# A change to a kernel

A Trainium2 kernel in raw Bass. Each change is traced through the code before it is run; then its result is given, and at the end why.

## The inputs

From the reference program:

~~~python
kernel_name = 'mk_decoder_postln_d1_seqx_r8_2ddfc9'
~~~

The reference program's inputs, by name, type and shape:

~~~text
x: float32 [16, 128, 256]
ctx_2048: float32 [16, 128, 256]
mask_Bx1xSxS_fk0: float32 [16, 1, 128, 128]
L0_attn_Wqkv: float32 [768, 256]
L0_attn_bqkv: float32 [768]
L0_attn_Wo: float32 [256, 256]
L0_attn_bo: float32 [256]
L0_xattn_Wq: float32 [256, 256]
L0_xattn_Wk: float32 [256, 256]
L0_xattn_Wv: float32 [256, 256]
L0_xattn_Wo: float32 [256, 256]
L0_xattn_gate: float32 [1, 32, 1, 1]
L0_ffn_wq: float32 [256, 2048]
L0_ffn_bq: float32 [2048]
L0_ffn_wk: float32 [256, 2048]
L0_ffn_bk: float32 [2048]
L0_ffn_wv: float32 [256, 2048]
L0_ffn_bv: float32 [2048]
L0_ffn_wo: float32 [2048, 256]
L0_ffn_bo: float32 [256]
L0_ffn_ln1_w: float32 [256]
L0_ffn_ln1_b: float32 [256]
L0_ffn_ln2_w: float32 [256]
L0_ffn_ln2_b: float32 [256]
L0_ffn_w_gate: float32 [256, 4]
L0_ffn_we1: float32 [4, 256, 256]
L0_ffn_be1: float32 [4, 256]
L0_ffn_we2: float32 [4, 256, 256]
L0_ffn_be2: float32 [4, 256]
~~~

## The kernel

This version passes the check below. Parts that the changes do not touch are left out, as marked.

~~~python
from contextlib import ExitStack
import numpy as np
import concourse.bass as bass
from concourse import mybir
F32 = mybir.dt.float32
F32R = mybir.dt.float32r
BF16 = mybir.dt.bfloat16
ALU = mybir.AluOpType
ACT = mybir.ActivationFunctionType
AX = mybir.AxisListType
EPS = 1e-5
VIA = {False: lambda t, i: False, True: lambda t, i: False}
FMAX = 3.4028234663852886e38
NB, S, D = 16, 128, 256
PAIRS_Q = [0, 0, 0, 1, 1, 2]
PAIRS_K = [0, 1, 2, 0, 1, 0]
class Lane:
    def __init__(self):
        self.todo, self.cur, self.rest = [], None, 0
    def busy(self):
        return self.cur is not None or len(self.todo) > 0
    def tick(self, force=False):
        self.rest -= 1
        if self.rest > 0 and not force:
            return
        while self.cur is not None or self.todo:
            if self.cur is None:
                self.cur = self.todo.pop(0)()
            r = next(self.cur, 0)
            if r:
                self.rest = r
                return
            self.cur = None
class Prog:
    def __init__(self, nc, ctx):
        self.nc, self.ctx = nc, ctx
        self.q = {e: [] for e in ("pe", "dve", "act", "pool", "sp")}
        self.sems, self.count, self.seen = {}, {}, {}
    def sem(self, name):
        if name not in self.sems:
            self.sems[name] = self.ctx.enter_context(self.nc.semaphore(name))
            self.count[name] = 0
        return self.sems[name]
    def wait(self, eng, toks):
        for t in toks:
            if t is None:
                continue
            name, v = t
            if self.seen.get((eng, name), 0) < v:
                self.seen[(eng, name)] = v
                s = self.sem(name)
                self.q[eng].append(lambda e, s=s, v=v: e.wait_ge(s, v))
    def op(self, eng, fn, waits=(), inc=None, by=1):
        self.wait(eng, waits)
        if inc is None:
            self.q[eng].append(fn)
            return None
        s = self.sem(inc)
        self.count[inc] += by
        self.q[eng].append(lambda e: fn(e).then_inc(s, by))
        return (inc, self.count[inc])
    def dma(self, out, in_, waits, inc, eng="sp"):
        return self.op(eng, lambda e: e.dma_start(out, in_), waits, inc, 16)
    def emit(self):
        with self.nc.Block() as block:
            def run(name):
                def body(e):
                    for f in self.q[name]:
                        f(e)
                return body
            block.sync(run("sp"))
            block.gpsimd(run("pool"))
            block.scalar(run("act"))
            block.vector(run("dve"))
            block.tensor(run("pe"))
def mm3(P, out, lh, ll, rh, rl, waits, start, stop, inc=None, skip=False):
    tok = None
    for n, (a, b) in enumerate(((lh, rh), (lh, rl), (ll, rh))):
        tok = P.op("pe", lambda e, a=a, b=b, n=n: e.matmul(
            out, a, b, start=start and n == 0, stop=stop and n == 2, skip_group_check=skip),
            waits if n == 0 else (), inc if n == 2 else None)
    return tok
def program(nc, I, out, phases=4, nchunks=8):
    ctx = ExitStack()
    P = Prog(nc, ctx)
    def sb(name, shape, dt=F32, st=ctx):
        return st.enter_context(nc.sbuf_tensor(name, shape, dt))
    bank = [ctx.enter_context(nc.psum_tensor(f"bank{k}", [128, 512], F32)) for k in range(8)]
    free = [() for _ in range(8)]
    X = sb("X", [128, NB, D])
# ... lines 91 to 97 left out
    ve = sb("ve", [128, 8])
    rstd = sb("rstd", [128, 8])
    loads = [P.dma(ident[:, :], I["c_ident"], (), "ld_c"),
             P.dma(causal[:, :], I["c_causal"], (), "ld_c"),
             P.dma(causalT[:, :], I["c_causalT"], (), "ld_c")]
    t_c = loads[-1]
    xv = I["x"].rearrange("b p d -> p b d")
    t_x = [P.dma(X[:, 2 * c:2 * c + 2, :], xv[:, 2 * c:2 * c + 2, :], (), f"ld_x{c}") for c in range(8)]
    t_idb = P.op("dve", lambda e: e.tensor_copy(identb[:, :], ident[:, :]), [t_c], "k_dve")
    t_half = P.op("dve", lambda e: e.memset(mhalf[:, :], -0.5), (), "k_dve")
    xdone = {b: (t_x[b // 2],) for b in range(NB)}
    ln_n = [0]
    ln_free = [() for _ in range(8)]
    z_free = [()]
    def layernorm(src, srcw, dst, dstw, name):
        k = ln_n[0] % 8
        ln_n[0] += 1
        t = P.op("dve", lambda e: e.bn_stats(stat[:, k, :], src), [*srcw, *ln_free[k]], "ln_dve")
        t = P.op("dve", lambda e: e.bn_aggr(mv[:, k, :], stat[:, k, :]), [t], "ln_dve")
        t = P.op("dve", lambda e: e.tensor_scalar(ve[:, k:k + 1], mv[:, k, 1:2], EPS, None, ALU.add), [t], "ln_dve")
        t = P.op("pool", lambda e: e.tensor_tensor(rstd[:, k:k + 1], ve[:, k:k + 1], mhalf[:, 0:1], ALU.pow),
                 [t, t_half], "ln_pool")
        def last():
            t2 = P.op("dve", lambda e: e.tensor_scalar(dst, src, mv[:, k, 0:1], rstd[:, k:k + 1],
                                                       ALU.subtract, ALU.mult), [t, *dstw], name)
            ln_free[k] = (t2,)
            return t2
        return last
    st_ab = ExitStack()
    STK = sb("stk", [128, 320, 128], BF16, st_ab)
    VPOOL = sb("vpool", [128, 256, 32], F32, st_ab)
    XTh_ = [sb(f"XTh{i}", [128, 2, 256], F32R, st_ab) for i in range(2)]
    XTl_ = [sb(f"XTl{i}", [128, 2, 256], F32R, st_ab) for i in range(2)]
    ab = sb("ab", [128, 2, 256], F32, st_ab)
    tt = sb("tt", [128, 4, 256], F32, st_ab)
    y = sb("y", [128, 2, 256], F32, st_ab)
    z = sb("z", [128, D], F32, st_ab)
    PB = [sb(f"PB{i}", [128, 3, 2, 256], BF16, st_ab) for i in range(2)]
    PT = [sb(f"PT{i}", [128, 512], F32, st_ab) for i in range(3)]
    R = sb("R", [128, 256], F32, st_ab)
    ON = sb("ON", [128, 256], F32, st_ab)
    OS = sb("OS", [128, 256], F32, st_ab)
    OTh = sb("OTh", [128, 256], F32R, st_ab)
    OTl = sb("OTl", [128, 256], F32R, st_ab)
    sc = {"ab": (), "pb": [(), ()], "npb": 0, "y": (), "tt": (), "bank7": False, "ab_held": False}
    xt_free = [(), ()]
    pt_free = [() for _ in range(3)]
    smallf = {"R": (), "ON": (), "OT": (), "XB": ()}
    ahead_lane, split_lane, end_lane, shift_lane, init_lane = Lane(), Lane(), Lane(), Lane(), Lane()
    lanes = (ahead_lane, split_lane, end_lane, shift_lane, init_lane)
    xnext = {}
    pv_done = {}
    B_STACK = [(i + 3) % 5 for i in range(5)]
    B_VP = [("s", 0, 160), ("a", 0, 192), ("s", 1, 224), ("a", 1, 128), ("s", 2, 96), ("a", 2, 0), ("s", 3, 32), ("a", 3, 64)]
    def drain(which):
        while any(l.busy() for l in which):
            for l in which:
                l.tick(True)
    def small_layer(L, nd, nh, adapter, st):
        nI = nh // 8
        w = 32 // nI
        half = nd // 2
        NQ = 32 if adapter else 16
        KR = 128 if adapter else 99
        KS_ = 128 if adapter else 96
        kinds = ("s", "a") if adapter else ("s",)
        U = (2 if adapter else 1) * 2 * nI
        UU = 2 * nI
        NBUF = 5 if adapter else 10
        NVP = 4 if adapter else 10
        CH = 2
        NCH = nchunks
        nkt = 3 if adapter else 2
        tens = ("q", "k", "a")[:nkt]
        def s_(n, shape, dt=F32):
            return sb(L + "_" + n, shape, dt, st)
        Wh = s_("Wh", [128, 2, 1024], F32R)
        Wl = s_("Wl", [128, 2, 1024], F32R)
        if adapter:
            tabs = s_("tabs", [128, 3, 128])
        else:
            tabs = VPOOL[:, 224:248, :].rearrange("p (t a) b -> p t (a b)", t=6)
        if adapter:
            QS = [STK[:, 64 * j:64 * j + 32, :] for j in B_STACK]
            KS = [STK[:, 64 * j + 32:64 * j + 48, :] for j in B_STACK]
            AS = [STK[:, 64 * j + 48:64 * j + 64, :] for j in B_STACK]
            VP = {k: [None] * NVP for k in kinds}
            for k, i, o in B_VP:
                VP[k][i] = VPOOL[:, o:o + 32, :]
            Wst = [VPOOL[:, 160 + 32 * n:192 + 32 * n, :].rearrange("p a b -> p (a b)") for n in range(2)]
        else:
            QS = [STK[:, 32 * i:32 * i + 16, :] for i in range(NBUF)]
            KS = [STK[:, 32 * i + 16:32 * i + 32, :] for i in range(NBUF)]
            VP = {"s": [VPOOL[:, 16 * i:16 * i + 16, :] for i in range(NVP)]}
            AS = None
# ... lines 193 to 200 left out
        if adapter:
            CX = s_("CX", [128, 2, 256])
            MK = [s_(f"MK{i}", [128, 2, 128]) for i in range(2)]
            MT = [s_(f"MT{i}", [128, 2, 128]) for i in range(2)]
# ... lines 205 to 209 left out
        RW = {k: 3 * nd + (6 if adapter and k == "q" else 0) for k in tens}
        DR = {k: [nc.dram_tensor(f"{L}dr{k}{i}", [2, RW[k] * nh * 128], BF16, kind="Internal").ap()
                  for i in range(2)] for k in tens}
        DS = [nc.dram_tensor(f"{L}ds{i}", [len(kinds), 3 * nh, 128], BF16, kind="Internal").ap() for i in range(2)]
# ... lines 214 to 223 left out
        def split_weights():
            for n in range(2):
                ns = slice(n * 1024, n * 1024 + 1024)
                twh = P.op("act", lambda e, n=n, ns=ns: e.activation(Whf[:, ns], Wst[n], ACT.Copy), [tw], "w_act")
                twl = P.op("dve", lambda e, n=n, ns=ns: e.tensor_tensor(Wlf[:, ns], Wst[n], Whf[:, ns].bitcast(F32), ALU.subtract),
                           [twh], "w_dve")
            wtok[:] = [twh, twl]
            if adapter:
                wtok.append(P.op("act", lambda e: e.activation(tg[:, :], gt[:, :], ACT.Tanh), [tw_g], "w_act"))
# ... lines 233 to 252 left out
        def from_a(bufs):
            out_ = []
            for p in bufs:
                last = [b for b in range(2 * nchunks) if b % 10 == p]
                if last:
                    if ("A", "s", last[-1]) not in pv_done:
                        return None
                    out_.append(pv_done[("A", "s", last[-1])])
            return out_ + [wtok_a[1]]
        def init_stack(i):
            p = 2 * B_STACK[i]
            while from_a((p, p + 1)) is None:
                yield 1
            fr = from_a((p, p + 1))
            ts = [P.op("pool", lambda e, T=T: e.memset(T, 0.0), fr, "z_pool") for T in (QS[i], KS[i], AS[i])]
            yield 1
            for T, r in ((KS, 48), (AS, 51)):
                for g in (0, 64):
                    t_ones[i] = P.dma(T[i][g + r:g + r + 3, :, :], ot[0:3, :], [ts[-1]], f"ld_o{i}")
            for k in tens:
                stack_free[(k, i)] = (ts[-1],)
        def init_vp(k, i, o):
            bufs = (o // 16, o // 16 + 1) if o < 160 else ()
            while from_a(bufs) is None or (o == 224 and ("A", 2 * nchunks - 1) not in xnext):
                yield 1
            more = (*a_last["bo"], *a_last["tabs"]) if o == 224 else ()
            vp_free[(k, i)] = (P.op("pool", lambda e: e.memset(VP[k][i], 0.0), [wtok[1], *more, *from_a(bufs)], "z_pool"),)
            yield 1
# ... lines 281 to 284 left out
        def dr_sem(k, i):
            if not adapter:
                return f"dr_{k}{i}"
            p = 2 * B_STACK[i]
            return {"q": f"dr_q{p}", "k": f"dr_k{p}", "a": f"dr_q{p + 1}"}[k]
        st_ready = {}
        cx_free = [()]
        mk_free = [() for _ in range(2)]
        mask_used = {}
        v_ready, m_ready, mt_ready, c_ready = {}, {}, {}, {}
        def load_small(c):
            i = c % 2
            c_ready[c] = P.dma(CX[:, :, :], I["ctx"].rearrange("b p d -> p b d")[:, 2 * c:2 * c + 2, :],
                               cx_free[0], "ld_cx")
        def load_mask(c):
            i = c % 2
            m_ready[c] = P.dma(MK[i][:, :, :], I["mask"].rearrange("b o p k -> p (b o) k")[:, 2 * c:2 * c + 2, :],
                               mk_free[i], f"ld_mk{i}")
        def pieces(c):
            out_ = []
            i2 = c % 2
            g = 6
            xt, xt_last, t_mk = {}, {}, {}
            def transpose_in(n):
                for b in range(2):
                    src = CX[:, b, :] if n else X[:, 2 * c + b, :]
                    sw = (c_ready[c],) if n else xdone[2 * c + b]
                    for t in range(2):
                        tk = P.op("pe", lambda e, t=t, src=src, b=b: e.transpose(
                            bank[g][:, t * 256 + b * 128:t * 256 + b * 128 + 128], src[:, t * 128:t * 128 + 128], ident[:, :]),
                            [*sw, *free[g], t_c], "xt_pe" if (b, t) == (1, 1) else None)
                if n:
                    cx_free[0] = (tk,)
                    if c + 1 < NCH:
                        load_small(c + 1)
                gh = XTh[n][:, :, :].rearrange("p a b -> p (a b)")
                gl = XTl[n][:, :, :].rearrange("p a b -> p (a b)")
                yield 1
                t1 = P.op("act", lambda e: e.activation(gh, bank[g][:, :], ACT.Copy), [tk, *xt_free[n]], "xt_act")
                yield 1
                t2 = P.op("dve", lambda e: e.tensor_tensor(gl, bank[g][:, :], gh.bitcast(F32), ALU.subtract),
                          [t1, *xt_free[n]], "xt_dve")
                free[g] = (t2,)
                xt[n] = (t1, t2)
                yield 1
            def masks():
                while c >= 2 and c - 2 not in mask_used:
                    yield 1
                for b in range(2):
                    tk = P.op("pe", lambda e, b=b: e.transpose(bank[g][:, b * 128:b * 128 + 128], MK[i2][:, b, :], ident[:, :]),
                              [t_mk[0], *free[g], t_c], "mt_pe" if b else None)
                yield 1
                t1 = P.op("act", lambda e: e.activation(MT[i2][:, :, :].rearrange("p a b -> p (a b)"), bank[g][:, 0:256], ACT.Copy),
                          [tk, *mask_used.get(c - 2, ())], "mt_act")
                free[g] = (t1,)
                mt_ready[c] = (t1, t_mk[0])
            def clamp():
                mkf = MK[i2][:, :, :].rearrange("p a b -> p (a b)")
                t_mk[0] = P.op("dve", lambda e: e.tensor_scalar(mkf, mkf, -FMAX, None, ALU.max), [m_ready[c]], "mk_dve")
                yield 1
            def project(ti):
                k = tens[ti]
                n = 1 if ti == 2 else 0
                col0 = 0 if ti == 0 else 256
                for hf in range(2):
                    for t in range(2):
                        cs = slice(col0 + hf * 128, col0 + hf * 128 + 128)
                        tk = mm3(P, bank[g][:, hf * 256:hf * 256 + 256], Wh[:, t, cs], Wl[:, t, cs],
                                 XTh[n][:, t, :], XTl[n][:, t, :], [*wtok, *xt[n], *free[g]],
                                 t == 0, t == 1, "pj_pe" if (hf, t) == (1, 1) else None)
                    yield 1
                while sc["ab_held"]:
                    yield 1
                sc["ab_held"] = True
                tev = []
                for hf in range(2):
                    if adapter:
                        f = lambda e, hf=hf: e.activation(ab[:, hf, :], bank[g][:, hf * 256:hf * 256 + 256], ACT.Copy,
                                                          scale=1.0 if ti else float(1.0 / np.sqrt(8.0)))
                    else:
                        f = lambda e, hf=hf: e.activation(ab[:, hf, :], bank[g][:, hf * 256:hf * 256 + 256], ACT.Identity,
                                                          bias=bcol[:, 2 * ti + hf:2 * ti + hf + 1])
                    tev.append(P.op("act", f, [tk, *sc["ab"]] + ([] if adapter else [tw_b]), "ab_act"))
                free[g] = (tev[-1],)
                split_lane.todo.append(lambda: split(ti, k, tev[1]))
                yield 2
            def split(ti, k, te):
                pb = sc["npb"] % 2
                sc["npb"] += 1
                if ti == 2:
                    src, e2 = ab, te
                else:
                    src = y
                    v3 = lambda a: a.rearrange("p (b s) -> p b s", b=2)
                    tc = 0 if ti == 0 or adapter else 3
                    v4 = lambda a: a.rearrange("p f (b s) -> p (f b) s", b=2)
                    cosb = tabs[:, tc, :].unsqueeze(1).to_broadcast([128, 4, 128])
                    for hf in range(2):
                        sinb = tabs[:, tc + 1 + hf, :].unsqueeze(1).to_broadcast([128, 2, 128])
                        p1 = P.op("pool", lambda e, hf=hf, sinb=sinb: e.tensor_tensor(
                            v3(tt[:, hf, :]), v3(ab[:, 1 - hf, :]), sinb, ALU.mult), [te, *sc["tt"], tw_t], "rp_pool")
                    d1 = P.op("dve", lambda e: e.tensor_tensor(v4(tt[:, 2:4, :]), v4(ab[:, :, :]), cosb, ALU.mult),
                              [te, *sc["tt"], tw_t], "rp_dve")
                    sc["ab"] = (p1, d1)
                    if not adapter:
                        a_last["tabs"] = (p1, d1)
                    sc["ab_held"] = False
                    e2 = P.op("pool", lambda e: e.tensor_tensor(y[:, :, :], tt[:, 2:4, :], tt[:, 0:2, :], ALU.add),
                              [d1, p1, *sc["y"]], "rp_pool")
                    sc["tt"] = (e2,)
                    yield 2
                h1 = P.op("act", lambda e: e.activation(PB[pb][:, 0, :, :], src[:, :, :], ACT.Copy),
                          [e2, *sc["pb"][pb]], "sp_act")
                h2 = P.op("pool", lambda e: e.tensor_tensor(y[:, :, :], src[:, :, :], PB[pb][:, 0, :, :], ALU.subtract),
                          [h1, *sc["y"]], "sp_pool")
                if ti == 2:
                    sc["ab"] = (h2,)
                    sc["ab_held"] = False
                yield 2
                h3 = P.op("act", lambda e: e.activation(PB[pb][:, 1, :, :], y[:, :, :], ACT.Copy), [h2], "sp_act")
                h4 = P.op("pool", lambda e: e.tensor_tensor(PB[pb][:, 2, :, :], y[:, :, :], PB[pb][:, 1, :, :], ALU.subtract),
                          [h3], "sp_pool")
                sc["y"] = (h4,)
                yield 1
                dr = DR[k][i2]
                wv = dr[:, 0:3 * nd * nh * 128].rearrange("b (a p t) -> b p a t", a=6, p=128)
                for b in range(2):
                    twr = P.dma(wv[b], PB[pb][:, :, :, b * 128:b * 128 + 128].rearrange("p a f t -> p (a f) t"),
                                [h4], f"dw_{k}{i2}")
                sc["pb"][pb] = (twr,)
                yield 2
                rows = dr.rearrange("b (r c) -> b r c", c=nh * 128)
                for b in range(2):
                    i3 = (2 * c + b) % NBUF
                    while (k, i3) not in stack_free:
                        yield 1
                    fr = stack_free.pop((k, i3))
                    T = {"q": QS, "k": KS, "a": AS}[k][i3]
# ... lines 423 to 436 left out
            def values(n, b):
                k = kinds[n]
                bi = (2 * c + b) % NVP
                while (k, bi) not in vp_free:
                    yield 1
                fr = vp_free.pop((k, bi))
                for t in range(2):
                    xs = slice(b * 128, b * 128 + 128)
                    tk = mm3(P, bank[g][:, 0:256], XTh[n][:, t, xs], XTl[n][:, t, xs], Wh[:, t, 512:768], Wl[:, t, 512:768],
                             [*xt[n], *wtok, *free[g]], t == 0, t == 1, "v_pe" if t else None)
                if b:
                    xt_free[n] = (tk,)
                yield 1
                vv = VP[k][bi][:, :, :].rearrange("p (g i) x -> p g i x", i=nI)
                src = bank[g][:, 0:256].rearrange("p (g i x) -> p g i x", i=nI, x=nd)
                for i in range(nI):
                    t1 = P.op("act", lambda e, i=i: e.activation(vv[:, :, i, w * i:w * i + w], src[:, :, i, :], ACT.Copy),
                              [tk, *fr], "v_act")
                free[g] = (t1,)
                v_ready[(k, 2 * c + b)] = t1
                yield 2
            if adapter:
                out_ += [lambda: transpose_in(1)]
            out_ += [lambda: transpose_in(0), lambda: project(0), lambda: project(1)]
            if adapter:
                out_ += [lambda: project(2), clamp, masks]
            for n in range(nkt - 1):
                for b in range(2):
                    out_.append(lambda n=n, b=b: values(n, b))
            return out_
        s_red, pv_last, shift_ready, o_done = {}, {}, {}, {}
        nmf = [(), ()]
        nmT_free = [(), ()]
        nmb_free = [()]
        def unit_of(u):
            b, r = divmod(u, U)
            kd, r = divmod(r, UU)
            t, i = divmod(r, nI)
            return b, kd, t, i, [(nh // 2) * t + nI * j + i for j in range(4)]
        def kst(kd):
            return (KS, AS)[kd] if adapter else KS
        def max_unit(u):
            b, kd, t, i, hs = unit_of(u)
            c, bb = divmod(b, 2)
            i3 = b % NBUF
            ts = slice(0, 128)
            kb = u % 2
            wt = [st_ready[("q", b)], st_ready[("a" if kd else "k", b)], t_ones[i3], *free[kb]]
            for j, h in enumerate(hs):
                tk = P.op("pe", lambda e, j=j, h=h: e.matmul(
                    bank[kb][:, j * 128:j * 128 + 128], QS[i3][0:KS_, h, ts], kst(kd)[i3][0:KS_, h % 16, ts],
                    start=True, stop=True), wt, "s_pe" if j == 3 else None)
            while nmf[b % 2] is None:
                shift_lane.tick(True)
            m = nm[b % 2]
            dst = m[:, kd, t, i, :]
            if kd == 0:
                mk = MK[c % 2][:, bb, :] if adapter else causal[:, :]
                mw = mt_ready[c] if adapter else (t_c,)
                for j in range(4):
                    sl = bank[kb][:, j * 128:j * 128 + 128]
                    tr = P.op("dve", lambda e, j=j, sl=sl: e.tensor_tensor_reduce(
                        out=sl, in0=sl, in1=mk, scale=-1.0, scalar=FMAX, op0=ALU.add, op1=ALU.min,
                        accum_out=dst[:, j:j + 1]), [tk, *mw, *nmf[b % 2]], "m_dve" if j == 3 else None)
            else:
                tr = P.op("dve", lambda e: e.tensor_reduce(dst, bank[kb][:, :].rearrange("p (a b) -> p a b", a=4),
                                                           AX.X, ALU.max, negate=True), [tk, *nmf[b % 2]], "m_dve")
            free[kb] = (tr,)
            if b % 2 == 1 and u % U == UU - 1:
                mk_free[c % 2] = (tr,)
            if u % U == U - 1:
                nmf[b % 2] = None
                shift_lane.todo.append(lambda: shift(b, tr))
        def shift(b, tr):
            c, bb = divmod(b, 2)
            i3 = b % NBUF
            nk = len(kinds)
            W_ = nk * nh
            src = nm[b % 2][:, :, :, :, :]
            t1 = None
            for kd in range(nk):
                for t in range(2):
                    o = t * (nh // 2)
                    t1 = P.op("dve", lambda e, kd=kd, t=t, o=o: e.tensor_copy(
                        nr[:, kd, o:o + nh // 2].rearrange("p (j i) -> p i j", j=4), src[:, kd, t, :, :]),
                        [tr, *nmb_free[0]], "sh_dve")
            nmf[b % 2] = (t1,)
            t2 = P.op("dve", lambda e: e.tensor_copy(nmb[:, :, 0, :], nr[:, :, :]), [t1, *nmb_free[0]], "sh_dve")
            t3 = P.op("dve", lambda e: e.tensor_tensor(nb[:, :, :], nr[:, :, :], nmb[:, :, 0, :], ALU.subtract), [t2], "sh_dve")
            t4 = P.op("dve", lambda e: e.tensor_copy(nmb[:, :, 1, :], nb[:, :, :]), [t3], "sh_dve")
            t5 = P.op("dve", lambda e: e.tensor_tensor(nmb[:, :, 2, :], nb[:, :, :], nmb[:, :, 1, :], ALU.subtract), [t4], "sh_dve")
            yield 2
            while sc["bank7"]:
                yield 1
            sc["bank7"] = True
            g = 7
            gv = bank[g][:, :].bitcast(BF16)
            for kd in range(nk):
                tk = P.op("pe", lambda e, kd=kd: e.transpose(gv[0:3 * nh, kd * 128:kd * 128 + 128],
                                                             nmb[:, kd, :, :].rearrange("p a b -> p (a b)"), identb[:, :]),
                          [t5, t_idb, *free[g]], "sh_pe" if kd == nk - 1 else None)
            nmb_free[0] = (tk,)
            yield 1
            nT = nmT[b % 2]
            ta = P.op("act", lambda e: e.activation(nT[:, :, :].rearrange("p a b -> p (a b)"), gv[0:3 * nh, 0:nk * 128], ACT.Copy),
                      [tk, *nmT_free[b % 2]], "sh_act")
            free[g] = (ta,)
            sc["bank7"] = False
            ds = DS[b % 2]
            td = P.dma(ds.rearrange("k p t -> p k t"), nT[:, :, :], [ta], f"ds{L}{b % 2}")
            nmT_free[b % 2] = (td,)
            yield 1
            dv = ds.rearrange("k (p h) t -> (k p) h t", p=3)
            for hg in range(2 if adapter else 1):
                row = 64 * hg + 48 if adapter else 96
                td = P.dma(QS[i3][row:row + 3 * nk, 16 * hg:16 * hg + 16, :], dv[:, 16 * hg:16 * hg + 16, :], [td],
                           f"dsh{L}{b % 2}")
            shift_ready[b] = td
        def via_pool(t, i):
            return VIA[adapter](t, i)
        def main_unit(u):
            b, kd, t, i, hs = unit_of(u)
            c, bb = divmod(b, 2)
            i3 = b % NBUF
            ts = slice(0, 128)
            kb = 2 + u % 2
            for j, h in enumerate(hs):
                tk = P.op("pe", lambda e, j=j, h=h: e.matmul(
                    bank[kb][:, j * 128:j * 128 + 128], kst(kd)[i3][0:KR, h % 16, ts], QS[i3][0:KR, h, ts],
                    start=True, stop=True), [shift_ready[b], t_ones[i3], *free[kb]], "t_pe" if j == 3 else None)
            pi = u % 3
            if kd == 0:
                mk = (MT[c % 2][:, bb, :] if adapter else causalT[:, :]).unsqueeze(1).to_broadcast([128, 4, 128])
                v4 = lambda a: a.rearrange("p (a b) -> p a b", a=4)
                mw = mt_ready[c] if adapter else (t_c,)
                if via_pool(t, i):
                    tm = P.op("act", lambda e: e.activation(PT[pi][:, :], bank[kb][:, :], ACT.Copy), [tk, *pt_free[pi]], "mt_act")
                    free[kb] = (tm,)
                    tm = P.op("pool", lambda e: e.tensor_tensor(v4(PT[pi][:, :]), v4(PT[pi][:, :]), mk, ALU.add),
                              [tm, *mw], "mt_pool")
                    return pi, tm
                tm = P.op("dve", lambda e: e.tensor_tensor(v4(PT[pi][:, :]), v4(bank[kb][:, :]), mk, ALU.add),
                          [tk, *pt_free[pi], *mw], "mt_dve")
                free[kb] = (tm,)
                te = P.op("act", lambda e: e.activation(PT[pi][:, :], PT[pi][:, :], ACT.Exp), [tm], "e_act")
            else:
                te = P.op("act", lambda e: e.activation(PT[pi][:, :], bank[kb][:, :], ACT.Exp), [tk, *pt_free[pi]], "e_act")
                free[kb] = (te,)
            return te
        def late_exp(pi, tm):
            return P.op("act", lambda e: e.activation(PT[pi][:, :], PT[pi][:, :], ACT.Exp), [tm], "e_act")
        def pv_unit(u, te):
            b, kd, t, i, hs = unit_of(u)
            ob = 4 + (b * len(kinds) + kd) % 2
            k = kinds[kd]
            bi = b % NVP
            first = (t, i) == (0, 0)
            last = (t, i) == (1, nI - 1)
            wt = [te, v_ready[(k, b)], t_one, *free[ob]]
            pi = u % 3
            for den in range(2):
                for j, h in enumerate(hs):
                    lw = ones[:, i, :] if den else VP[k][bi][:, h, :]
                    cs = den * 256 + t * 128
                    tk = P.op("pe", lambda e, j=j, lw=lw, cs=cs, den=den: e.matmul(
                        bank[ob][32 * j:32 * j + 32, cs:cs + 128], lw, PT[pi][:, j * 128:j * 128 + 128],
                        start=first and den == 0, stop=last and den == 1, skip_group_check=True),
                        wt, "pv_pe" if (den, j) == (1, 3) else None)
            pt_free[pi] = (tk,)
# ... lines 606 to 615 left out
        def normalise(b, kd, ob, tk):
            dst = ON if kd or not adapter else OS
            for t in range(2):
                sl = slice(t * 128, t * 128 + 128)
                t1 = P.op("dve", lambda e, t=t, sl=sl: e.reciprocal(R[:, sl], bank[ob][:, 256 + t * 128:384 + t * 128]),
                          [tk, *smallf["R"]], "n_dve")
                yield 1
            if adapter and kd:
                for t in range(2):
                    sl = slice(t * 128, t * 128 + 128)
                    t2 = P.op("dve", lambda e, t=t, sl=sl: e.scalar_tensor_tensor(
                        out=ON[:, sl], in0=bank[ob][:, sl], scalar=tg[:, t:t + 1], in1=R[:, sl],
                        op0=ALU.mult, op1=ALU.mult), [t1, wtok[2], *smallf["ON"]], "n_dve")
            else:
                t2 = P.op("dve", lambda e: e.tensor_tensor(dst[:, :], bank[ob][:, 0:256], R[:, :], ALU.mult),
                          [t1, *smallf["ON"], *smallf["XB"]], "n_dve")
            free[ob] = (t2,)
            smallf["R"] = (t2,)
            if adapter and kd == 0:
                yield 1
                return
            if adapter:
                t2 = P.op("pool", lambda e: e.tensor_tensor(ON[:, :], ON[:, :], OS[:, :], ALU.add), [t2], "n_pool")
                yield 1
                t3 = P.op("act", lambda e: e.activation(OTh[:, :], ON[:, :], ACT.Copy), [t2, *smallf["OT"]], "n_act")
                t4 = P.op("pool", lambda e: e.tensor_tensor(OTl[:, :], ON[:, :], OTh[:, :].bitcast(F32), ALU.subtract),
                          [t3, *smallf["OT"]], "n_pool")
            else:
                for t in range(2):
                    sl = slice(t * 128, t * 128 + 128)
                    t3 = P.op("act", lambda e, t=t, sl=sl: e.activation(OTh[:, sl], ON[:, sl], ACT.Identity,
                                                                        bias=bcol[:, 4 + t:5 + t]),
                              [t2, *smallf["OT"]], "n_act")
                for t in range(2):
                    sl = slice(t * 128, t * 128 + 128)
                    t4 = P.op("dve", lambda e, t=t, sl=sl: e.scalar_tensor_tensor(
                        out=OTl[:, sl], in0=ON[:, sl], scalar=bcol[:, 4 + t:5 + t], in1=OTh[:, sl].bitcast(F32),
                        op0=ALU.add, op1=ALU.subtract), [t3, *smallf["OT"]], "n_dve")
            smallf["ON"] = (t3, t4)
            if adapter:
                resid = X[:, b, :]
                rw = xdone[b]
            else:
                resid = OS[:, :]
                rw = (P.op("pool", lambda e: e.tensor_tensor(OS[:, :], X[:, b, :], bo, ALU.add),
                           [*xdone[b], tw_bo, *smallf["XB"]], "xb_pool"),)
                a_last["bo"] = rw
            yield 2 if adapter else 5
            toks = (t3, t4)
            while sc["bank7"]:
                yield 1
            sc["bank7"] = True
            g = 7
            for t in range(2):
                sl = slice(t * 128, t * 128 + 128)
                tk = mm3(P, bank[g][:, 0:256], OTh[:, sl], OTl[:, sl], Wh[:, t, 768:1024], Wl[:, t, 768:1024],
                         [*toks, *free[g]], t == 0, t == 1, "wo_pe" if t else None)
            smallf["OT"] = (tk,)
            yield 1
            tz_ = P.op("dve", lambda e: e.tensor_tensor(z[:, :], bank[g][:, 0:256], resid, ALU.add),
                       [tk, *rw, *z_free[0]], "z_dve")
            free[g] = (tz_,)
            sc["bank7"] = False
            smallf["XB"] = (tz_,)
            fin = layernorm(z[:, :], (tz_,), X[:, b, :], (), "ln_dve")
            yield 1
            tx = fin()
            z_free[0] = (tx,)
            xdone[b] = (tx,)
            xnext[(L, b)] = True
            if adapter:
                saved[b] = P.dma(x2d[b], X[:, b, :], [tx], f"sv{b // 4}")
        NU = NCH * 2 * U
        LAG = U + (10 if adapter else 8)
        ahead = 1 if adapter else 2
        if adapter:
            load_small(0)
            for c in range(min(2, NCH)):
                load_mask(c)
        else:
            for c in range(min(ahead, NCH)):
                ahead_lane.todo += pieces(c)
            drain(lanes)
        delay = 6 if adapter else 0
        pend = {}
        def force():
            for l in lanes:
                l.tick(True)
        def step(s):
            r = s % (2 * U)
            if s < NU and r == delay and s // (2 * U) + ahead < NCH:
                ahead_lane.todo += pieces(s // (2 * U) + ahead)
            if s < NU:
                b, kd = s // U, s % U // UU
                while ("q", b) not in st_ready or ("ak"[kd == 0], b) not in st_ready or (adapter and b // 2 not in mt_ready):
                    force()
                max_unit(s)
            shift_lane.tick()
            end_lane.tick()
            ahead_lane.tick()
            split_lane.tick()
            v = s - LAG
            if 0 <= v < NU:
                while v // U not in shift_ready:
                    shift_lane.tick(True)
                    end_lane.tick(True)
                pend[v] = main_unit(v)
            if isinstance(pend.get(v - 1, ("",))[0], int):
                pend[v - 1] = late_exp(*pend[v - 1])
            end_lane.tick()
            ahead_lane.tick()
            split_lane.tick()
            if 0 <= v - 2 < NU:
                b, kd = (v - 2) // U, (v - 2) % U // UU
                while (kinds[kd], b) not in v_ready or free[4 + (b * len(kinds) + kd) % 2] is None:
                    force()
                pv_unit(v - 2, pend.pop(v - 2))
            shift_lane.tick()
# ... lines 734 to 739 left out
            if adapter and s < NU:
                if r == 0 and 2 <= c < NCH:
                    load_mask(c)
        return dict(step=step, n=NU, steps=NU + LAG + 3, pieces=pieces, split_weights=split_weights, wtok=wtok,
                    init=init_q if adapter else None)
    x2d = nc.dram_tensor("x2", [NB, 128, 256], F32, kind="Internal").ap()
    saved = {}
    layer_free, wtok_a, a_last = [], [], {}
    LA = small_layer("A", 16, 16, False, st_ab)
    wtok_a.extend(LA["wtok"])
    LB = small_layer("B", 8, 32, True, st_ab) if phases >= 2 else None
# ... lines 751 to 792 left out
    def norm(b):
        fins[b] = layernorm(src[:, c * n + b, :], xdone[c * n + b], XN[:, b, :], xn_free[b], "xn_dve")
    def norm2(b):
        tn[b] = fins[b]()
# ... lines 797 to 820 left out
def big_attention(P, nc, I, st, st2, sb, bank, free, X, xdone, ident, causal, t_c, layernorm, layer_free, x2d, saved, nb):
    L = "C"
    enter = tuple(layer_free)
    def s_(n, shape, dt=F32):
        return sb(L + "_" + n, shape, dt, st)
    def k_(n, shape, dt=F32):
        return sb(L + "_" + n, shape, dt, st2)
    W = 2048
    Wh = [k_(f"Wh{i}", [128, W], F32R) for i in range(2)]
    Wl = [k_(f"Wl{i}", [128, W], F32R) for i in range(2)]
    XN = k_("XN", [128, 4, 256])
    XF = k_("XF", [128, 2, 512])
# ... lines 833 to 843 left out
    QK = [s_(f"QK{i}", [128, 2, 512]) for i in range(3)]
    V = [s_(f"V{i}", [128, 4, 256]) for i in range(2)]
    Pt = [s_(f"P{i}", [128, 512]) for i in range(2)]
    PT = s_("PT", [128, 512])
# ... lines 848 to 861 left out
    def load_half(src, n, dst, sem, waits):
        return P.dma(dst, src[:, n * 1024:n * 1024 + 1024], waits, sem)
    def split_half(i, n, src, waits):
        ns = slice(n * 1024, n * 1024 + 1024)
        a = P.op("act", lambda e: e.activation(Wh[i][:, ns], src, ACT.Copy), waits, "w_act")
        b = P.op("dve", lambda e: e.tensor_tensor(Wl[i][:, ns], src, Wh[i][:, ns].bitcast(F32), ALU.subtract), [a], "w_dve")
        wt.setdefault(i, ())
        wt[i] += (a, b)
        return b
    gs = [0]
    def gb():
        gs[0] ^= 1
        g = 6 + gs[0]
        def fr(t=None):
            if t is None:
                return free[g]
            free[g] = (t,)
        return g, fr
# ... lines 880 to 892 left out
    def prepare(c):
        return normed_transposed(P, L, c, 4, X, xdone, wcol, t_w, XN, xn_free, XF, XTh[0], XTl[0],
                                 lambda: (*xt_free[0], *xf_free[0]), bank, gb, ident, t_c, layernorm)
# ... lines 896 to 937 left out
    def scores(u):
        qi, kb, qk = u % 2, u % 2, u % 3
        for b in range(4):
            bs = slice(b * 128, b * 128 + 128)
            tk = P.op("pe", lambda e, bs=bs: e.matmul(bank[kb][:, bs], QK[qk][:, 0, bs], QK[qk][:, 1, bs],
                                                      start=True, stop=True),
                      [ready[(u, 0)], ready[(u, 1)], *free[kb]], "s_pe" if b == 3 else None)
        qk_free[qk] = (tk,)
        for b in range(4):
            sl = bank[kb][:, b * 128:b * 128 + 128]
            tr = P.op("dve", lambda e, b=b, sl=sl: e.tensor_tensor_reduce(
                out=sl, in0=sl, in1=causal[:, :], scale=-1.0, scalar=FMAX, op0=ALU.add, op1=ALU.min,
                accum_out=nm[qi][:, b:b + 1]), [tk, *nmf[qi]], "m_dve" if b == 3 else None)
        return tr
    def exps(u, tr):
        qi = kb = u % 2
        for b in range(4):
            bs = slice(b * 128, b * 128 + 128)
            te = P.op("act", lambda e, b=b, bs=bs: e.activation(Pt[qi][:, bs], bank[kb][:, bs], ACT.Exp, scale=-1.0,
                                                                bias=nm[qi][:, b:b + 1], accum_out=sm[qi][:, b:b + 1]),
                      [tr, *p_free[qi], *smf[qi]], "e_act" if b == 3 else None)
        free[kb] = (te,)
        nmf[qi] = (te,)
        return te
    def soft(u, te):
        qi = u % 2
        td = P.op("dve", lambda e: e.reciprocal(rc[qi][:, :], sm[qi][:, :]), [te, *smf[qi]], "r_dve")
        tp = P.op("pool", lambda e: e.tensor_tensor(
            Pt[qi][:, :].rearrange("p (a b) -> p a b", a=4), Pt[qi][:, :].rearrange("p (a b) -> p a b", a=4),
            rc[qi][:, :].unsqueeze(2).to_broadcast([128, 4, 128]), ALU.mult), [td], "r_pool")
        smf[qi] = (tp,)
        return tp
    def turn(u, tp):
        qi = u % 2
        for b in range(4):
            bs = slice(b * 128, b * 128 + 128)
            tk = P.op("pe", lambda e, bs=bs: e.transpose(bank[2][:, bs], Pt[qi][:, bs], ident[:, :]),
                      [tp, t_c, *free[2]], "t_pe" if b == 3 else None)
        p_free[qi] = (tk,)
        ta = P.op("act", lambda e: e.activation(PT[:, :], bank[2][:, :], ACT.Copy), [tk, *pt_free[0]], "pt_act")
        free[2] = (ta,)
        return ta
    def pv(u, c, ta):
        hp, hh = divmod(u % 16, 2)
        h = 2 * hp + hh
        for b in range(4):
            bs = slice(b * 128, b * 128 + 128)
            tk = P.op("pe", lambda e, b=b, bs=bs: e.matmul(bank[3][:, bs], V[hp % 2][:, b, hh * 128:hh * 128 + 128],
                                                           PT[:, bs], start=True, stop=True),
                      [ta, ready[("v", c, hp, 0)], ready[("v", c, hp, 1)], *free[3]], "pv_pe" if b == 3 else None)
        pt_free[0] = (tk,)
# ... lines 989 to 997 left out
    def outp(u, toks):
        hp, hh = divmod(u % 16, 2)
        cs = slice(1536 + hh * 256, 1536 + hh * 256 + 256)
        for b in range(4):
            yb = 4 + b // 2
            bs = slice(b * 128, b * 128 + 128)
            for n, (x_, w_) in enumerate(((OTh, Wh), (OTh, Wl), (OTl, Wh))):
                tk = P.op("pe", lambda e, b=b, n=n, x_=x_, w_=w_, yb=yb, bs=bs: e.matmul(
                    bank[yb][:, (b % 2) * 256:(b % 2) * 256 + 256], x_[:, bs], w_[hp][:, cs],
                    start=(u % 16 == 0 and b % 2 == 0 and n == 0), stop=(u % 16 == 15 and b % 2 == 1 and n == 2),
                    skip_group_check=True), [*toks, *wt[hp], *free[yb]], "y_pe" if (b, n) == (3, 2) else None)
        ot_free[0] = (tk,)
        return tk
    def residual(c, tk):
        for b in range(4):
            yb = 4 + b // 2
            bi = 4 * c + b
            t1 = P.op("dve", lambda e, b=b, yb=yb, bi=bi: e.tensor_tensor(
                X[:, bi, :], bank[yb][:, (b % 2) * 256:(b % 2) * 256 + 256], X[:, bi, :], ALU.add),
                [tk, *xdone[bi], saved[bi]], "x_dve")
            free[yb] = (t1,)
            t2 = P.op("pool", lambda e, bi=bi: e.tensor_tensor(X[:, bi, :], X[:, bi, :], bo[:, :], ALU.add),
                      [t1, t_bo], "x_pool")
            xdone[bi] = (t2,)
# ... lines 1022 to 1031 left out
    NU = 16 * nch
    te, tp, ta, to, w_last = {}, {}, {}, {}, {}
# ... lines 1034 to 1042 left out
    for u in range(NU + 3):
# ... lines 1044 to 1074 left out
        if c + 1 < nch:
# ... lines 1076 to 1079 left out
            if r == 13:
                xt_free[0] = (tlast,)
                while steps:
                    steps.pop(0)()
        elif c + 1 == nch:
# ... lines 1085 to 1102 left out
            if r == 13:
                xt_free[0] = (tlast,)
                while dsteps:
                    dsteps.pop(0)()
    layer_free.clear()
    layer_free.extend([tk, *xdone[nb - 1], *[t for k in range(8) for t in free[k]]])
    return dict(Wh=Wh[:2], Wl=Wl[:2], XN=XN, XF=XF, XTh=XTh[0], XTl=XTl[0], wcol=wcol2, t_w=t_w2, xt=dxt, wt=(*wt[0], *wt[1]))
def experts(P, nc, I, st, sb, bank, free, X, xdone, ident, causal, t_c, layernorm, layer_free, x2d, saved, nb, ov, kept):
    L = "D"
    enter = tuple(layer_free)
    def s_(n, shape, dt=F32):
        return sb(L + "_" + n, shape, dt, st)
# ... lines 1115 to 1119 left out
    XN = kept["XN"]
    XF = [kept["XF"], s_("XF1", [128, 2, 512])]
    XTh = [kept["XTh"], s_("XTh1", [128, 2, 512], F32R)]
    XTl = [kept["XTl"], s_("XTl1", [128, 2, 512], F32R)]
    G = [s_(f"G{i}", [128, 512]) for i in range(2)]
    HH = [s_(f"HH{i}", [128, 8, 512], F32R) for i in range(2)]
    HL = [s_(f"HL{i}", [128, 8, 512], F32R) for i in range(2)]
# ... lines 1127 to 1147 left out
    def gb():
        gs[0] = (gs[0] + 1) % 4
        g = 4 + gs[0]
        def fr(t=None):
            if t is None:
                return free[g]
            free[g] = (t,)
        return g, fr
# ... lines 1156 to 1164 left out
    def load_x2(c):
        x2t[c] = P.dma(X2[c % 2][:, :, :], x2d[4 * c:4 * c + 4].rearrange("b p d -> p b d"),
                       [*[saved[4 * c + b] for b in range(4)], *x2_free[c % 2]], f"ld_x2{c % 2}")
    def prepare(c):
        return normed_transposed(P, L, c, 4, X, xdone, wcol, t_w, XN, xn_free, XF[c % 2], XTh[c % 2], XTl[c % 2],
                                 lambda: xt_free[c % 2], bank, gb, ident, t_c, layernorm)
    def gate(c, xt):
# ... lines 1172 to 1178 left out
        D_ = lambda fn, w: P.op("dve", fn, w, "g_dve")
# ... lines 1180 to 1210 left out
        e_, it = divmod(m, 2)
# ... lines 1212 to 1224 left out
    def combine(c, b, hd, tcomb):
# ... lines 1226 to 1229 left out
        for e_ in range(4):
            kb = e_
            for it in range(2):
                m = e_ * 2 + it
                cs = slice(m * 256, m * 256 + 256)
                tk = mm3(P, bank[kb][:, 0:256], HH[i][:, m, bs], HL[i][:, m, bs], W2h[:, cs], W2l[:, cs],
                         [*hd[m], *wt, *free[kb]], it == 0, it == 1, "o_pe" if it else None)
            t1 = P.op("dve", lambda e, e_=e_, kb=kb: e.tensor_tensor(tb[e_ % 2][:, :], bank[kb][:, 0:256], b2[:, e_, :], ALU.add),
                      [tk, t_b2, *yf[yi]] + ([] if e_ < 2 else [tprev[e_ % 2]]), "o_dve")
            free[kb] = (t1,)
            in1 = X2[i][:, b, :] if e_ == 0 else y[yi][:, :]
            t2 = P.op("dve", lambda e, e_=e_, in1=in1: e.scalar_tensor_tensor(
# ... lines 1242 to 1247 left out
        def last():
            t = fin()
            yf[yi] = (t,)
            P.dma(ov[:, bi, :], X[:, bi, :], [t], "st_o")
# ... lines 1252 to 1288 left out
def tables():
# ... lines 1290 to 1295 left out
    def tab(theta, pos, nh, scale):
        ang = (pos[None, :] * theta[:, None]).astype(f)
        ang = np.repeat(ang, nh, axis=0)
        co, si = np.cos(ang), np.sin(ang)
        sc = f(scale)
        return np.stack([co * sc, -si * sc, si * sc, co, -si, si], axis=1).astype(f)
    bf = mybir.dt.np(BF16)
    c["c_zero"] = np.zeros((6, 4096), bf)
# ... lines 1304 to 1311 left out
    si[64:] *= -1
    sc = f(1.0 / np.sqrt(128.0))
    c["Ctabs"] = np.stack([co * sc, si * sc, co, si], axis=1).astype(f)
    return c
def rows_ktile(w):
    return np.ascontiguousarray(w.reshape(2, 128, -1).transpose(1, 0, 2).reshape(128, -1))
def halves(nd, nh):
    return np.array([h * nd + f * (nd // 2) + d for f in range(2) for d in range(nd // 2) for h in range(nh)])
def layouts(a):
    f = {}
    pA, pB = halves(16, 16), halves(8, 32)
    W = np.asarray(a["L0_attn_Wqkv"]).T
# ... lines 1324 to 1354 left out
def kernel(**inputs):
    import concourse.bacc as bacc
    from concourse.bass_utils import run_bass_kernel_spmd as run
    nc = bacc.Bacc("TRN2", target_bir_lowering=False, num_devices=1)
    arrays = {**tables(), **layouts(inputs)}
    I = {k: nc.dram_tensor("in_" + k, v.shape, mybir.dt.from_np(v.dtype), kind="ExternalInput").ap()
         for k, v in arrays.items()}
    out = nc.dram_tensor("out_0", (NB, S, D), F32, kind="ExternalOutput").ap()
    program(nc, I, out)
    r = run(nc, [{"in_" + k: v for k, v in arrays.items()}], core_ids=[0])
    return r.results[0]["out_0"]
~~~

## The check

Each version is built for the chip and then run in the instruction-level simulator with its race detector on. The run must end, and the outputs must be finite and agree with the reference within bounds. A version can fail by a data race, a semaphore race, a deadlock, NaN or inf, wrong values, a read of memory that it has not written, or a refusal by the build. The simulator fills memory that was never written with NaN and refuses most reads of bytes that still belong to an earlier tile.

## Change 1, to the kernel above

~~~diff
--- before.py
+++ after.py
@@ -9,6 +9,7 @@
 ACT = mybir.ActivationFunctionType
 AX = mybir.AxisListType
 EPS = 1e-5
+M1, M2 = 2, 2
 VIA = {False: lambda t, i: False, True: lambda t, i: False}
 FMAX = 3.4028234663852886e38
 NB, S, D = 16, 128, 256
@@ -139,7 +140,7 @@
     OS = sb("OS", [128, 256], F32, st_ab)
     OTh = sb("OTh", [128, 256], F32R, st_ab)
     OTl = sb("OTl", [128, 256], F32R, st_ab)
-    sc = {"ab": (), "pb": [(), ()], "npb": 0, "y": (), "tt": (), "bank7": False, "ab_held": False}
+    sc = {"ab": (), "pb": [(), ()], "npb": 0, "y": (), "tt": (), "max_bank": 1, "ab_held": False}
     xt_free = [(), ()]
     pt_free = [() for _ in range(3)]
     smallf = {"R": (), "ON": (), "OT": (), "XB": ()}
@@ -326,7 +327,7 @@
                           [t1, *xt_free[n]], "xt_dve")
                 free[g] = (t2,)
                 xt[n] = (t1, t2)
-                yield 1
+                yield M2
             def masks():
                 while c >= 2 and c - 2 not in mask_used:
                     yield 1
@@ -338,6 +339,7 @@
                           [tk, *mask_used.get(c - 2, ())], "mt_act")
                 free[g] = (t1,)
                 mt_ready[c] = (t1, t_mk[0])
+                yield M1
             def clamp():
                 mkf = MK[i2][:, :, :].rearrange("p a b -> p (a b)")
                 t_mk[0] = P.op("dve", lambda e: e.tensor_scalar(mkf, mkf, -FMAX, None, ALU.max), [m_ready[c]], "mk_dve")
@@ -481,6 +483,7 @@
             i3 = b % NBUF
             ts = slice(0, 128)
             kb = u % 2
+            sc["max_bank"] = kb
             wt = [st_ready[("q", b)], st_ready[("a" if kd else "k", b)], t_ones[i3], *free[kb]]
             for j, h in enumerate(hs):
                 tk = P.op("pe", lambda e, j=j, h=h: e.matmul(
@@ -526,22 +529,17 @@
             t4 = P.op("dve", lambda e: e.tensor_copy(nmb[:, :, 1, :], nb[:, :, :]), [t3], "sh_dve")
             t5 = P.op("dve", lambda e: e.tensor_tensor(nmb[:, :, 2, :], nb[:, :, :], nmb[:, :, 1, :], ALU.subtract), [t4], "sh_dve")
             yield 2
-            while sc["bank7"]:
-                yield 1
-            sc["bank7"] = True
-            g = 7
+            g = sc["max_bank"] ^ 1
             gv = bank[g][:, :].bitcast(BF16)
             for kd in range(nk):
                 tk = P.op("pe", lambda e, kd=kd: e.transpose(gv[0:3 * nh, kd * 128:kd * 128 + 128],
                                                              nmb[:, kd, :, :].rearrange("p a b -> p (a b)"), identb[:, :]),
                           [t5, t_idb, *free[g]], "sh_pe" if kd == nk - 1 else None)
             nmb_free[0] = (tk,)
-            yield 1
             nT = nmT[b % 2]
             ta = P.op("act", lambda e: e.activation(nT[:, :, :].rearrange("p a b -> p (a b)"), gv[0:3 * nh, 0:nk * 128], ACT.Copy),
                       [tk, *nmT_free[b % 2]], "sh_act")
             free[g] = (ta,)
-            sc["bank7"] = False
             ds = DS[b % 2]
             td = P.dma(ds.rearrange("k p t -> p k t"), nT[:, :, :], [ta], f"ds{L}{b % 2}")
             nmT_free[b % 2] = (td,)
@@ -660,11 +658,8 @@
                 rw = (P.op("pool", lambda e: e.tensor_tensor(OS[:, :], X[:, b, :], bo, ALU.add),
                            [*xdone[b], tw_bo, *smallf["XB"]], "xb_pool"),)
                 a_last["bo"] = rw
-            yield 2 if adapter else 5
+            yield 5 if adapter else 5
             toks = (t3, t4)
-            while sc["bank7"]:
-                yield 1
-            sc["bank7"] = True
             g = 7
             for t in range(2):
                 sl = slice(t * 128, t * 128 + 128)
@@ -675,7 +670,6 @@
             tz_ = P.op("dve", lambda e: e.tensor_tensor(z[:, :], bank[g][:, 0:256], resid, ALU.add),
                        [tk, *rw, *z_free[0]], "z_dve")
             free[g] = (tz_,)
-            sc["bank7"] = False
             smallf["XB"] = (tz_,)
             fin = layernorm(z[:, :], (tz_,), X[:, b, :], (), "ln_dve")
             yield 1
~~~

### Trace

1. The hunks in order.
 - New constants `M1, M2 = 2, 2`.
 - `sc` loses "bank7" and gains `"max_bank": 1`.
 - `transpose_in` ends with `yield M2` (was 1). It touches only lane pacing around bank 6, XTh and XTl.
 - `masks` gains a final `yield M1`, after `mt_ready[c]` is set.
 - `max_unit` records `sc["max_bank"] = kb`, with kb = u % 2.
 - `shift` drops the bank 7 flag, uses `g = sc["max_bank"] ^ 1` (bank 0 or 1), and loses the yield between its transposes and the ACT copy.
 - `normalise` yields 5 for the adapter layer (was 2), keeps `g = 7`, and loses the flag.

2. Bank 7 after the removal. The flag kept `shift` and `normalise` apart during the `yield 1` between `wo_pe` and `z_dve`, when `free[7]` still holds the old token. Which other tracer could issue into bank 7 in that gap? `shift` has left it; `pieces` uses 6, `main_unit` 2 and 3, `pv_unit` 4 and 5, `max_unit` 0 and 1. Could two normalise generators overlap? A `Lane` holds one `cur` and takes the next only after `self.cur = None`. The append of normalise lies in left-out lines, but the lane name and ticks fit `end_lane`. The next `mm3` waits `*free[g]`, which is then `(tz_,)`. No second user remains.

3. The new bank of `shift`, ordinary case, layer A: U = 4, and u = 3 ends batch 0. `max_unit(3)` sets max_bank = 1, records `free[1] = (tr,)` and queues shift. The next tick issues the DVE copies and yields 2. Suppose the resume falls after `max_unit(4)`: max_bank = 0, so g = 1. The transposes wait `[t5, t_idb, *free[g]]`, and `free[1]` is unit 3's last `m_dve` increment, after all four DVE accesses to that bank. The ACT copy waits `tk`, then `free[1] = (ta,)`. Unit 5 builds `wt` with `*free[kb]`, so its matmuls wait for `sh_act`. The order DVE, PE, ACT, PE is all by semaphores.

4. The critical moment is inside `max_unit`: the matmuls are already issued into bank kb when `while nmf[b % 2] is None: shift_lane.tick(True)` runs, and `free[kb]` still names the previous user. Would a transpose overwrite live scores? `sc["max_bank"] = kb` is set before the matmuls, so g is the other bank. Middle trip, layer B, U = 16: u = 32 has kb = 0, so g = 1. Its last user is unit 31, whose `free[1] = (tr,)` was recorded before `max_unit(31)` returned. The live bank 0 is not touched.

5. Could the yield inside `shift` leave a stale g? g is chosen after `yield 2`, and from there to `free[g] = (ta,)` there is no yield. Had the old `yield 1` stayed, the next unit could have entered bank g before the ACT read was recorded; its removal makes selection, writes, read and token one traced stretch. Repeated forced ticks may run several shifts in turn, each waiting on the previous `ta`.

6. Last trips and the layer boundary. Layer A has NU = 64, so unit 63 uses bank 1 and its late shift takes bank 0 if no B unit came first. `free[0]` is then unit 62's token. If a B unit came first, it wrote the shared `sc["max_bank"]`, so even an A shift forced within a B unit avoids its bank. Layer C's `scores` waits `*free[kb]`, so `sh_act` is respected there too.

7. PSUM contents. The bf16 transposes clear bits in bank 0 or 1, as the Trainium skill's PSUM page describes for 1- or 2-byte outputs. Could that spoil a partial sum? Score matmuls in `max_unit` are each `start=True, stop=True`, so no accumulation stays open. Shape for layer A: 48 partitions by 128 bf16; layer B: 96 by 256 bf16, 512 bytes of the 2048. The columns written are those ACT copies: `gv[0:3 * nh, 0:nk * 128]`. Even widths from a bank start fill aligned words. ACT may read PSUM at 2-byte dtype. No unwritten bytes are read.

8. Bank conflicts. ACT reads bank g while DVE may still reduce bank kb: different banks. PE cannot write g until `ta`. Nothing pairs two engines on one bank.

9. Deadlock. The unit after a shift now waits for `ta`, which waits `nmT_free[b % 2]`, an SP DMA of two batches earlier. Can that DMA sit behind something waiting on this PE work? Every token passed to `P.op` comes from an instruction already appended, and each queue keeps trace order, so a wait always points backwards in the trace: no cycle. For build-time loops, `shift` no longer polls any flag, so `shift_lane.tick(True)` always advances it. Increments of `sh_pe`, `sh_act` and `m_dve` each stay on one engine, with monotone counts.

10. `masks` and `transpose_in` pacing. `mt_ready[c]` is set before `yield M1`, so a waiter sees it at once. After the yield no instruction is left, and `free[6] = (t1,)` is already stored. In `transpose_in`, `xt[n]` and `free[6]` precede `yield M2`. Later pieces therefore issue later only. Could they be too late? `step` loops `force()` until `st_ready`, `mt_ready` and `v_ready` exist, and `tick(True)` ignores `rest`. `masks` polls `c - 2 not in mask_used`: at s = 32c, v = 32c - 26 is already beyond chunk c - 2, whose end is 32c - 32, so a forced loop can finish. Where `mask_used` is set is left out.

11. `yield 5` in adapter `normalise`. The output bank was released by `free[ob] = (t2,)` before this yield. OTh and OTl are reused only by a later normalise on the same lane, guarded by `smallf["OT"]`. Per kd there are 8 units and two end ticks each, 16 ticks, against about 10 for the longer path; a lag is caught by the `free[...] is None` loop. The final drain before layer C is in left-out lines; layer A already had 5 here, and the printed lines show no dependence on 2.

12. Forecast: no fault follows from the printed lines. The riskiest new access is the transpose into bank 0 or 1 issued in the middle of `max_unit`; `sc["max_bank"] = kb` before the matmuls, with `*free[g]` and `free[g] = (ta,)`, closes it. The remaining doubt lies in the unseen draining and lane code. The version is expected to pass.

Verdict before the run: it passes the check (chance of passing: 91 in 100).

### Result

The version failed with a semaphore race.

~~~text
SemaphoreRace: SP (I-171) increments semaphore 156:dshA0 from 16 to 32 and is not ordered after PE (I-10972)'s wait for it >= 16, which can be met by SP (I-143) (incremented it to 16) and also by this update: on hardware the wait may pass after either.
~~~

## Trying a fix

The message says that the second increment of `dshA0` (I-171) can satisfy PE's wait for 16 in place of I-143. Layer A gives I-143 to batch 0 and I-171 to batch 2, both from `shift`. Unit 11 queues `shift(2)`; after `yield 2` it resumes in step 12, before `main_unit(0)`, since LAG is 12. With the inner `yield 1`, the ACT copy followed `main_unit(0)`'s exponent in ACT order, hence PE's wait. The change removed that yield, so copy and both DMAs escape this order. `ta` waits only for the old `ds` DMA, not its `dsh` reader. The repair can order the new `dsh` after the old one. Waiting at the `ds` DMA also protects `DS[b % 2]` from being overwritten while read, in both layers.

~~~diff
--- before.py
+++ after.py
@@ -542,5 +542,5 @@
             free[g] = (ta,)
             ds = DS[b % 2]
-            td = P.dma(ds.rearrange("k p t -> p k t"), nT[:, :, :], [ta], f"ds{L}{b % 2}")
+            td = P.dma(ds.rearrange("k p t -> p k t"), nT[:, :, :], [ta, shift_ready.get(b - 2)], f"ds{L}{b % 2}")
             nmT_free[b % 2] = (td,)
             yield 1
~~~

SP now waits for batch b - 2's final `dsh` count before it writes the same DRAM buffer. The increment to 32 therefore follows the increment that PE counted, even if PE has not waited yet. The first two batches pass None, which `wait` skips. Every added wait names an earlier SP DMA, so it makes no cycle, and no memory is added. The remaining risk is another order that the removed yield supplied through left-out lines. Chance of passing: 87 in 100.

The patched version passed the check.

The run confirms that the added wait clears the reported race without a deadlock; the patched version was not run on a chip. The patch cures the fault, and SP's wait also keeps `DS[b % 2]` from being rewritten before its reader ends. Later SP work queues behind that wait. The cause's "`ta` waits only for the old `ds` DMA" is false: `[tk, *nmT_free[b % 2]]` also names the transposes.

## Why change 1 failed

The rule decides the case: for a wait for at least a count, an increment that the wait did not count is safe when it is ordered after the wait, or after the increments that the wait counted. Before change 1 the first form held, through ACT's in-order queue. The patched version supplies the second form, whether or not PE's wait has passed.

On a chip, the DMA page says two in-flight DMAs sharing a semaphore can fill a wait with partial counts. The printed lines do not settle whether batch 0's DMA has landed by then, so harm is unclear (not run).

The trace in hindsight. Step 9 went wrong. It counted "Increments of `sh_pe`, `sh_act` and `m_dve`" and stopped at one incrementing engine and monotone counts. It never visited `dshA0`, where the next increment needs an order after PE's wait or after the increment counted by it. Its argument about waits pointing backwards in the trace rules out a cycle, not this race.

Step 5 treated the removal of `yield 1` only as a gain for bank g. It did not list what used to stand between the transposes and `ta` on ACT. Steps 3 and 6 ran the loops for banks only. Step 12's "no fault follows from the printed lines" is therefore false: the semaphore name, `LAG` and the `shift_lane` ticks in `step` are all printed, and the riskiest change was the earlier `ta`, not the bank choice.

`DS[b % 2]` is also reused by batch 2. The trace did not check that its write follows batch 0's read; the patched version orders the two by SP's wait.

To carry over. When a yield is removed from an interleaved instruction stream, list the instructions it kept ahead on each in-order queue, and for every semaphore that is incremented again after a wait, check that each increment which that wait did not count is still ordered after the wait, or after the increments that it counted.
